# A change to a kernel

A Trainium2 kernel in Tile for eight cores. Each change is traced through the code before it is run; then its result is given, and at the end why.

## The inputs

From the reference program:

~~~python
kernel_name = 'mk_xattn_ffn_d1_seqx_r4_a789c2'
~~~

The reference program's inputs, by name, type and shape, before any split over the cores:

~~~text
x: bfloat16 [4, 512, 256]
ctx_1024: bfloat16 [4, 512, 256]
L0_xattn_Wq: bfloat16 [256, 256]
L0_xattn_bq: bfloat16 [256]
L0_xattn_Wo: bfloat16 [256, 256]
L0_xattn_bo: bfloat16 [256]
L0_ffn_gate_w: bfloat16 [8, 256]
L0_ffn_gate_b: bfloat16 [8]
L0_ffn_w1: bfloat16 [8, 256, 352]
L0_ffn_b1: bfloat16 [8, 352]
L0_ffn_w3: bfloat16 [8, 256, 352]
L0_ffn_b3: bfloat16 [8, 352]
L0_ffn_w2: bfloat16 [8, 352, 256]
L0_ffn_b2: bfloat16 [8, 256]
L0_ffn_sw1: bfloat16 [256, 352]
L0_ffn_sb1: bfloat16 [352]
L0_ffn_sw3: bfloat16 [256, 352]
L0_ffn_sb3: bfloat16 [352]
L0_ffn_sw2: bfloat16 [352, 256]
L0_ffn_sb2: bfloat16 [256]
~~~

## The kernel

This version passes the check below.

~~~python
from concourse import mybir
import concourse.bass as bass
from concourse.masks import make_identity
BF = mybir.dt.bfloat16
F32 = mybir.dt.float32
U32 = mybir.dt.uint32
I32 = mybir.dt.int32
AF = mybir.ActivationFunctionType
OP = mybir.AluOpType
AX = mybir.AxisListType
ENG = mybir.EngineType
EPS = 1e-5
NCH = 25
WARM = 5
GROUPS = [list(range(8))]
QLIM, KSCALE = 160.0, 0.4375
def input_shard_spec():
    return {
        "x": (("core_a", "core_b"), "hbm", None),
        "ctx_1024": (("core_a", "core_b"), None, None),
    }
def nosync(tc, a, b, why):
    tc.add_manual_dep(
        a.ins, b.ins.name,
        mybir.DependencyInfo(mybir.DependencyClass.NoSync, mybir.DependencyReason.DATA),
        reason=why,
    )
def kernel(tc, ins, outs):
    nc = tc.nc
    x, ctx = ins["x"], ins["ctx_1024"]
    Wq, bq, Wo, bo = (ins["L0_xattn_" + n] for n in ("Wq", "bq", "Wo", "bo"))
    P = {n: ins["L0_ffn_" + n] for n in ("gate_w", "gate_b", "w1", "b1", "w3", "b3", "w2", "b2", "sw1", "sb1", "sw3", "sb3", "sw2", "sb2")}
    out = outs[0]
    with (
        tc.sbuf_pool(name="cst", bufs=1) as cst,
        tc.sbuf_pool(name="wrk", bufs=2) as wrk,
        tc.psum_pool(name="ps", bufs=1) as ps,
    ):
        def T(shape, dt, name, pool=cst, **k):
            return pool.tile(shape, dt, name=name, **k)
        def SC(dt=F32):
            return scores.tile([128, 1024 if dt == F32 else 2048], dt, name="sc", tag="sc", bufs=2)
        def LB():
            return hidden.tile([128, 512], F32, name="lb", tag="lb", bufs=4)
        def FB(dt=F32):
            return ps.tile([128, 512 if dt == F32 else 1024], dt, name="fb", tag="fb", bufs=2)
        def MB(dt=F32):
            return ps.tile([128, 512 if dt == F32 else 1024], dt, name="mb", tag="mb", bufs=1)
        def OB(dt=F32):
            return ps.tile([128, 512 if dt == F32 else 1024], dt, name="ob", tag="ob", bufs=1)
        xs = T([128, 2, 256], BF, "xs")
        cx = T([128, 4, 256], BF, "cx")
        wq = T([128, 2, 256], BF, "wq")
        wo = T([128, 2, 256], BF, "wo")
        rq = T([2, 128], BF, "rq")
        rows = T([64, 128], BF, "rows")
        bob = T([128, 256], BF, "bob")
        gbb = T([128, 8], BF, "gbb")
        gw = T([8, 256], BF, "gw")
        b2a = T([128, 256], BF, "b2a")
        nc.scalar.dma_start(out=xs[:], in_=x[0].rearrange("(j p) d -> p j d", p=128))
        nc.sync.dma_start(out=cx[:], in_=ctx[0].rearrange("(j p) d -> p j d", p=128))
        nc.sync.dma_start(out=wq[:], in_=Wq[:, :].rearrange("(k p) d -> p k d", p=128))
        nc.sync.dma_start(out=rq[:], in_=bq[:].rearrange("(k p) -> k p", p=128))
        nc.scalar.preload_act_table_set("natural_log_exp_and_others")
        ident = T([128, 128], BF, "ident")
        make_identity(nc, ident[:])
        zero = T([128, 512], BF, "zero")
        nc.vector.memset(zero[:], 0.0)
        epst = T([128, 1], F32, "epst")
        nc.vector.memset(epst[:], EPS)
        mask = T([128, 8, 128], BF, "mask")
        nc.vector.memset(mask[:], 1.0)
        for hs in (0, 4):
            m = mask[:, hs:hs + 4, :]
            nc.gpsimd.affine_select(out=m, in_=m, compare_op=OP.is_ge, fill=0.0, base=-16 * hs,
                                    pattern=[[-16, 4], [0, 128]], channel_multiplier=1)
            nc.gpsimd.affine_select(out=m, in_=m, compare_op=OP.is_ge, fill=0.0, base=16 * hs + 15,
                                    pattern=[[16, 4], [0, 128]], channel_multiplier=-1)
        vaug = T([128, 4, 16, 17], BF, "vaug")
        nc.vector.memset(vaug[:, :, :, 16:17], 1.0)
        nc.vector.memset(rows[:], 0.0)
        nc.vector.memset(b2a[:], 0.0)
        ones = T([128, 128], BF, "ones")
        nc.vector.memset(ones[:], 1.0)
        ones16 = T([16, 128], BF, "ones16")
        nc.gpsimd.memset(ones16[:], 1.0)
        own = T([68, 4], BF, "own")
        nc.gpsimd.memset(own[:], 1.0)
        nc.gpsimd.affine_select(out=own[:], in_=own[:], compare_op=OP.is_ge, fill=0.0, base=0, pattern=[[-17, 4]], channel_multiplier=1)
        nc.gpsimd.affine_select(out=own[:], in_=own[:], compare_op=OP.is_ge, fill=0.0, base=16, pattern=[[17, 4]], channel_multiplier=-1)
        iota8 = T([128, 8], F32, "iota8")
        nc.gpsimd.iota(iota8[:], pattern=[[1, 8]], base=0, channel_multiplier=0, allow_small_or_imprecise_dtypes=True)
        w1 = T([128, 2, 3168], BF, "w1")
        w3 = T([128, 2, 3168], BF, "w3")
        w2 = T([128, NCH, 256], BF, "w2")
        nc.sync.dma_start(out=wo[:], in_=Wo[:, :].rearrange("(k p) d -> p k d", p=128))
        nc.sync.dma_start(out=bob[:], in_=bo[:].partition_broadcast(128))
        nc.sync.dma_start(out=gw[:], in_=P["gate_w"][:, :])
        for w, src in ((w1, "sw1"), (w3, "sw3")):
            nc.sync.dma_start(out=w[:, :, 2816:3168], in_=P[src][:, :].rearrange("(k p) h -> p k h", p=128))
        nc.sync.dma_start(out=rows[2:24, :], in_=P["b1"][:, :].flatten().rearrange("(c p) -> c p", p=128))
        nc.sync.dma_start(out=rows[24:26, :], in_=P["sb1"][0:256].rearrange("(c p) -> c p", p=128))
        nc.sync.dma_start(out=rows[26:27, 0:96], in_=P["sb1"][256:352].rearrange("(c p) -> c p", p=96))
        nc.sync.dma_start(out=rows[27:49, :], in_=P["b3"][:, :].flatten().rearrange("(c p) -> c p", p=128))
        nc.sync.dma_start(out=rows[49:51, :], in_=P["sb3"][0:256].rearrange("(c p) -> c p", p=128))
        nc.sync.dma_start(out=rows[51:52, 0:96], in_=P["sb3"][256:352].rearrange("(c p) -> c p", p=96))
        nc.sync.dma_start(out=gbb[:], in_=P["gate_b"][:].partition_broadcast(128))
        for e0 in (0, 2, 4, 6):
            for w, src in ((w1, "w1"), (w3, "w3")):
                for k in range(2):
                    nc.sync.dma_start(
                        out=w[:, k, e0 * 352:(e0 + 2) * 352].rearrange("p (e h) -> p e h", e=2),
                        in_=P[src][e0:e0 + 2, k * 128:(k + 1) * 128, :].rearrange("e p h -> p e h"),
                    )
        nc.sync.dma_start(out=w2[:, 22:24, :], in_=P["sw2"][0:256, :].rearrange("(c p) d -> p c d", p=128))
        nc.sync.dma_start(out=w2[0:96, 24, :], in_=P["sw2"][256:352, :])
        nc.sync.dma_start(out=b2a[0:8, :], in_=P["b2"][:, :])
        nc.sync.dma_start(out=b2a[8:9, :], in_=P["sb2"][:].unsqueeze(0))
        w2f = P["w2"][:, :, :].rearrange("e h d -> (e h) d")
        for a, b in ((0, 11), (11, 22)):
            nc.sync.dma_start(out=w2[:, a:b, :], in_=w2f[a * 128:b * 128, :].rearrange("(c p) d -> p c d", p=128))
        st = T([128, 2, 6], F32, "st")
        mv = T([128, 2, 2], F32, "mv")
        rstd = T([128, 2], F32, "rstd")
        xn = T([128, 2, 256], BF, "xn")
        xnT = [T([128, 2, 128], BF, f"xnT{j}") for j in range(2)]
        QT = [[T([128, 128], BF, f"QT{j}{c}") for c in range(2)] for j in range(2)]
        KT = [T([128, 512], BF, f"KT{c}") for c in range(2)]
        bqb = T([128, 2], BF, "bqb")
        bq32 = T([128, 2], F32, "bq32")
        Qb = [[[T([128, 4, 128], BF, f"Qb{j}{c}{h}") for h in range(2)] for c in range(2)] for j in range(2)]
        ctT = [T([128, 512], BF, f"ctT{k}") for k in range(2)]
        sqK = [T([128, 512], BF, f"sqK{c}") for c in range(2)]
        sqQ = [[T([128, 128], BF, f"sqQ{j}{c}") for c in range(2)] for j in range(2)]
        indK = T([128, 8], BF, "indK")
        gm = T([128, 1], F32, "gm")
        gf = T([128, 1], BF, "gf")
        gi = T([128, 1], I32, "gi")
        cB = T([128, 256], F32, "cB")
        xr = T([128, 2, 256], F32, "xr")
        U = [T([128, NCH, 128], BF, f"U{j}") for j in range(2)]
        H = [T([128, NCH, 128], BF, f"H{j}") for j in range(2)]
        rwp = [T([128, 128], BF, f"rwp{j}") for j in range(2)]
        x2 = [T([128, 256], F32, f"x2{j}") for j in range(2)]
        x2T = [T([128, 2, 128], BF, f"x2T{j}") for j in range(2)]
        rw = [T([128, 8], F32, f"rw{j}") for j in range(2)]
        rwT = [T([128, 128], BF, f"rwT{j}") for j in range(2)]
        biasT = T([128, 64], F32, "biasT")
        gwT = T([128, 2, 8], BF, "gwT")
        for j in range(2):
            nc.gpsimd.memset(U[j][:, 24, :], 0.0)
            nc.gpsimd.memset(rwp[j][:], 0.0)
            nc.gpsimd.memset(rwp[j][:, 8:9], 1.0)
        def xstats(j):
            nc.vector.bn_stats(st[:, j, :], xs[:, j, :])
        def xaggr(j):
            nc.vector.bn_aggr(mv[:, j, :], st[:, j, :])
        def xrstd(j):
            nc.scalar.activation(rstd[:, j:j + 1], mv[:, j, 1:2], AF.Ln, bias=epst[:])
            nc.scalar.activation(rstd[:, j:j + 1], rstd[:, j:j + 1], AF.Exp, scale=-0.5)
        def xnorm(j):
            nc.vector.tensor_scalar(xn[:, j, :], xs[:, j, :], mv[:, j, 0:1], rstd[:, j:j + 1], OP.subtract, OP.mult)
        def xtrans(j, bank=MB):
            p = bank(BF)
            for k in range(2):
                nc.tensor.transpose(p[:, k * 128:(k + 1) * 128], xn[:, j, k * 128:(k + 1) * 128], ident[:])
            nc.vector.tensor_copy(xnT[j][:].rearrange("p k t -> p (k t)"), p[:, 0:256])
        def qproj(j, c, pool):
            q = pool()
            for k in range(2):
                nc.tensor.matmul(q[:, 0:128], wq[:, k, c * 128:(c + 1) * 128], xnT[j][:, k, :], start=k == 0, stop=k == 1)
            nc.vector.tensor_scalar(QT[j][c][:], q[:, 0:128], bq32[:, c:c + 1], None, OP.add)
        def qmask(j, c, h, eng):
            eng.tensor_tensor(Qb[j][c][h][:], QT[j][c][:].unsqueeze(1).to_broadcast([128, 4, 128]),
                              mask[:, 4 * h:4 * h + 4, :], OP.mult)
        def kproj(c):
            kp = FB()
            for k in range(2):
                nc.tensor.matmul(kp[:], wq[:, k, c * 128:(c + 1) * 128], ctT[k][:], start=k == 0, stop=k == 1)
            return kp
        def vproj(t2, eng):
            vp = FB()
            for t in (2 * t2, 2 * t2 + 1):
                for k in range(2):
                    nc.tensor.matmul(vp[:, (t % 2) * 256:(t % 2) * 256 + 256], ctT[k][:, t * 128:(t + 1) * 128], wq[:, k, :], start=k == 0, stop=k == 1)
            (eng.copy if eng is nc.scalar else eng.tensor_copy)(
                vaug[:, 2 * t2:2 * t2 + 2, :, 0:16], vp[:].rearrange("p (t h d) -> p t h d", t=2, d=16))
        def gwt(bank):
            rps = bank(BF)
            for k in range(2):
                nc.tensor.transpose(rps[:, 8 * k:8 + 8 * k], gw[:, k * 128:(k + 1) * 128], ident[0:8, 0:8])
            nc.vector.tensor_copy(gwT[:], rps[:, 0:16].rearrange("p (k e) -> p k e", k=2))
        def biast(bank):
            rps = bank(BF)
            nc.tensor.transpose(rps[:, 0:64], rows[:], ident[0:64, 0:64])
            nc.vector.tensor_copy(biasT[:], rps[:, 0:64])
        def residual(bank):
            cbp = bank()
            for c in range(2):
                nc.tensor.matmul(cbp[:, 0:256], bqb[:, c:c + 1].to_broadcast([128, 128]), wo[:, c, :], start=c == 0, stop=c == 1)
            nc.vector.tensor_tensor(cB[:], cbp[:, 0:256], bob[:], OP.add)
            for j in range(2):
                nc.gpsimd.tensor_tensor(xr[:, j, :], xs[:, j, :], cB[:], OP.add)
        def guard_squares():
            for c in range(2):
                nc.vector.tensor_tensor(sqK[c][:], KT[c][:], KT[c][:], OP.mult)
                for j in range(2):
                    nc.vector.tensor_tensor(sqQ[j][c][:], QT[j][c][:], QT[j][c][:], OP.mult)
        def guard_flag(bank):
            gp = bank()
            for c in range(2):
                for t in range(4):
                    i = c * 4 + t
                    nc.tensor.matmul(gp[:, i * 8:(i + 1) * 8], sqK[c][:, t * 128:(t + 1) * 128], indK[:], start=True, stop=True)
                for j in range(2):
                    i = 8 + c * 2 + j
                    nc.tensor.matmul(gp[:, i * 8:(i + 1) * 8], sqQ[j][c][:], mask[:, :, 0], start=True, stop=True)
            nc.vector.tensor_reduce(gm[:], gp[:, 0:96], AX.X, OP.max)
            nc.vector.tensor_scalar(gf[:], gm[:], QLIM, None, OP.is_gt)
        def guard_sum(bank):
            gp = bank()
            nc.tensor.matmul(gp[:, 0:1], ones[:], gf[:], start=True, stop=True)
            nc.vector.tensor_copy(gi[:], gp[:, 0:1])
        att = {}
        def S(k):
            j, s, p2 = k // 8, (k % 8) // 2, k % 2
            c, h = s // 2, s % 2
            sc = SC()
            for i in range(2):
                t = 2 * p2 + i
                nc.tensor.matmul(sc[:, i * 512:(i + 1) * 512], KT[c][:, t * 128:(t + 1) * 128],
                                 Qb[j][c][h][:].rearrange("p h q -> p (h q)"), start=True, stop=True)
            att[k] = sc
        def E(k):
            j, s, p2 = k // 8, (k % 8) // 2, k % 2
            if p2 == 0:
                att["pt", j, s] = T([128, 4, 512], BF, "pt", wrk)
            pt = att["pt", j, s]
            nc.scalar.activation(pt[:, 2 * p2:2 * p2 + 2, :], att.pop(k)[:].rearrange("p (t n) -> p t n", t=2), AF.Exp, scale=0.25)
        def PV(k):
            j, s = k // 8, (k % 8) // 2
            if s == 0:
                att["o", j] = OB()
            ov = att["o", j][:, 0:272].rearrange("p (h d) -> p h d", d=17)
            pt = att.pop(("pt", j, s))
            for h in range(4):
                for t in range(4):
                    nc.tensor.matmul(ov[:, 4 * s + h, :], pt[:, t, h * 128:(h + 1) * 128], vaug[:, t, 4 * s + h, :],
                                     start=t == 0, stop=t == 3)
        def normalise(at, o):
            ov = o[:, 0:272].rearrange("p (h d) -> p h d", d=17)
            rs = T([128, 16], F32, "rs", wrk)
            nc.vector.reciprocal(rs[:], ov[:, :, 16])
            nc.vector.tensor_tensor(at[:].rearrange("p (h d) -> p h d", d=16), ov[:, :, 0:16],
                                    rs[:].unsqueeze(2).to_broadcast([128, 16, 16]), OP.mult)
        def finish_attention(j):
            at = att["at", j] = T([128, 256], BF, "at", wrk)
            normalise(at, att["o", j])
            with tc.If(unsafe > 0, preferred_fallthrough_block=False):
                mx = T([128, 16], F32, "mx", wrk)
                mb = T([128, 16], BF, "mb", wrk)
                mT = T([16, 128], BF, "mT", wrk)
                mm = T([16, 16, 128], BF, "mm", wrk)
                for h in range(16):
                    s = FB()
                    nc.tensor.matmul(s[:], Qb[j][h // 8][h // 4 % 2][:, h % 4, :], KT[h // 8][:], start=True, stop=True)
                    nc.vector.tensor_reduce(mx[:, h:h + 1], s[:], AX.X, OP.max)
                nc.vector.tensor_scalar(mb[:], mx[:], -1.0, None, OP.mult)
                tp = MB(BF)
                nc.tensor.transpose(tp[0:16, 0:128], mb[:], ident[:])
                nc.vector.tensor_copy(mT[:], tp[0:16, 0:128])
                nc.vector.tensor_tensor(mm[:], mT[:].unsqueeze(1).to_broadcast([16, 16, 128]),
                                        ident[0:16, 0:16].unsqueeze(2).to_broadcast([16, 16, 128]), OP.mult)
                o = OB()
                for s in range(4):
                    pm = T([128, 4, 512], BF, "pm", wrk, bufs=1)
                    wm = T([68, 4, 128], BF, "wm", wrk, bufs=1)
                    for t in range(4):
                        sc = FB()
                        nc.tensor.matmul(sc[:], KT[s // 2][:, t * 128:(t + 1) * 128],
                                         Qb[j][s // 2][s % 2][:].rearrange("p h q -> p (h q)"), start=True, stop=False)
                        nc.tensor.matmul(sc[:], ones16[:], mm[:, 4 * s:4 * s + 4, :].rearrange("p h q -> p (h q)"),
                                         start=False, stop=True)
                        nc.scalar.activation(pm[:, t, :], sc[:], AF.Exp, scale=0.25)
                    w = MB()
                    for t in range(4):
                        nc.tensor.matmul(w[0:68, :], vaug[:, t, 4 * s:4 * s + 4, :].rearrange("p h d -> p (h d)"), pm[:, t, :],
                                         start=t == 0, stop=t == 3)
                    nc.vector.tensor_tensor(wm[:], w[0:68, :].rearrange("p (h q) -> p h q", h=4),
                                            own[:].unsqueeze(2).to_broadcast([68, 4, 128]), OP.mult)
                    for h in range(4):
                        nc.tensor.matmul(o[:, 68 * s:68 * s + 68], wm[:, h, :], ident[0:68, 0:68], start=h == 0, stop=h == 3)
                normalise(at, o)
        def mid(j):
            def turn(dst, src):
                tp = MB(BF)
                for k in range(2):
                    nc.tensor.transpose(tp[:, k * 128:(k + 1) * 128], src[:, k * 128:(k + 1) * 128], ident[:])
                nc.vector.tensor_copy(dst[:].rearrange("p k t -> p (k t)"), tp[:, 0:256])
            at = att["at", j]
            aT = T([128, 2, 128], BF, "aT", wrk)
            turn(aT, at)
            yield "aT"
            op = MB()
            for k in range(2):
                nc.tensor.matmul(op[:, 0:256], aT[:, k, :], wo[:, k, :], start=k == 0, stop=k == 1)
            nc.vector.tensor_tensor(x2[j][:], op[:, 0:256], xr[:, j, :], OP.add)
            s2 = T([128, 6], F32, "s2", wrk)
            m2 = T([128, 2], F32, "m2", wrk)
            r2 = T([128, 1], F32, "r2", wrk)
            nc.vector.bn_stats(s2[:], x2[j][:])
            nc.vector.bn_aggr(m2[:], s2[:])
            yield "x2"
            nc.scalar.activation(r2[:], m2[:, 1:2], AF.Ln, bias=epst[:])
            att["exp"] = nc.scalar.activation(r2[:], r2[:], AF.Exp, scale=-0.5)
            yield "r2"
            x2n = T([128, 256], BF, "x2n", wrk)
            nc.vector.tensor_scalar(x2n[:], x2[j][:], m2[:, 0:1], r2[:], OP.subtract, OP.mult)
            xf = T([128, 256], F32, "xf", wrk)
            xl = T([128, 256], BF, "xl", wrk)
            xlT = T([128, 2, 128], BF, "xlT", wrk)
            nc.gpsimd.tensor_scalar(xf[:], x2[j][:], m2[:, 0:1], r2[:], OP.subtract, OP.mult)
            nc.gpsimd.tensor_tensor(xl[:], xf[:], x2n[:], OP.subtract)
            yield "x2n"
            turn(x2T[j], x2n)
            yield "x2T"
            turn(xlT, xl)
            yield "xlT"
            lg = MB()
            for n, (v, k) in enumerate([(v, k) for v in (x2T[j], xlT) for k in range(2)]):
                nc.tensor.matmul(lg[:, 0:8], v[:, k, :], gwT[:, k, :], start=n == 0, stop=n == 3)
            nm = T([128, 1], F32, "nm", wrk)
            ex = T([128, 8], F32, "ex", wrk)
            se = T([128, 1], F32, "se", wrk)
            sm = T([128, 8], F32, "sm", wrk)
            bi = T([128, 8], F32, "bi", wrk)
            t8 = T([128, 8], F32, "t8", wrk)
            i8 = T([128, 8], U32, "i8", wrk)
            f2 = T([128, 2], F32, "f2", wrk)
            r0 = T([128, 8], F32, "r0", wrk)
            nc.vector.tensor_reduce(nm[:], lg[:, 0:8], AX.X, OP.max, negate=True)
            yield "logits"
            if j == 0:
                nc.scalar.activation(ex[:], lg[:, 0:8], AF.Exp, bias=nm[:], accum_out=se[:])
                yield "ex"
            else:
                th = T([128, 8], F32, "th", wrk)
                nh = T([128, 1], F32, "nh", wrk)
                nc.vector.tensor_scalar(nh[:], nm[:], 0.5, None, OP.mult)
                a = nc.scalar.activation(th[:], lg[:, 0:8], AF.Tanh, bias=nh[:], scale=0.5)
                nosync(tc, a, att["exp"], "tanh table after the exps")
                yield "ex"
                nc.vector.tensor_scalar(ex[:], th[:], -1.0, 1.0, OP.mult, OP.add)
                yield
                nc.vector.reciprocal(ex[:], ex[:])
                yield
                nc.vector.scalar_tensor_tensor(ex[:], th[:], 1.0, ex[:], OP.add, OP.mult)
                yield
                nc.vector.tensor_reduce(se[:], ex[:], AX.X, OP.add)
                yield
            nc.vector.reciprocal(se[:], se[:])
            yield
            nc.vector.tensor_scalar(sm[:], ex[:], se[:], None, OP.mult)
            yield
            nc.vector.tensor_tensor(bi[:], sm[:], gbb[:], OP.add)
            yield
            nc.vector.max(t8[:], bi[:])
            yield
            nc.vector.max_index(i8[:], t8[:], bi[:])
            yield
            nc.vector.tensor_copy(f2[:], i8[:, 0:2])
            yield
            nc.vector.scalar_tensor_tensor(r0[:], iota8[:], f2[:, 0:1], sm[:], OP.is_equal, OP.mult)
            nc.vector.scalar_tensor_tensor(rw[j][:], iota8[:], f2[:, 1:2], sm[:], OP.is_equal, OP.mult)
            yield
            nc.vector.tensor_tensor(rw[j][:], rw[j][:], r0[:], OP.add)
            yield
            nc.vector.tensor_copy(rwp[j][:, 0:8], rw[j][:])
            yield
            tp = MB(BF)
            nc.tensor.transpose(tp[:, 0:128], rwp[j][:], ident[:])
            nc.vector.tensor_copy(rwT[j][:], tp[:, 0:128])
            att["rw"] = 1
            yield "rw"
        tails = []
        class Unit:
            def __init__(self, j, cs):
                self.j, self.cs = j, [(i, c, 96 if c == 24 else 128) for i, c in enumerate(cs)]
            def mm(self, bank, fold=False):
                self.b, self.a, self.fold = bank(), bank(), fold
                n, c0 = len(self.cs), self.cs[0][1]
                for wt, f in ((w3, self.b), (w1, self.a)):
                    pre = fold and wt is w1
                    if pre:
                        nc.tensor.matmul(f[:, 0:n * 128], rows[:], ident[0:64, 2 + c0:2 + c0 + n].unsqueeze(2).to_broadcast([64, n, 128]),
                                         start=True, stop=False)
                    for i, c, m in self.cs:
                        for k in range(2):
                            nc.tensor.matmul(f[0:m, i * 128:(i + 1) * 128], wt[:, k, c * 128:c * 128 + m],
                                             x2T[self.j][:, k, :], start=k == 0 and not pre,
                                             stop=k == 1 and (not pre or i == n - 1))
            def bias(self, eng):
                n = len(self.cs)
                self.tb = T([128, 4, 128], BF, "tb", wrk, bufs=6)
                for i, c, m in self.cs:
                    b, b3c = self.b[0:m, i * 128:(i + 1) * 128], biasT[0:m, 27 + c:28 + c]
                    if eng == "act":
                        nc.scalar.activation(self.tb[0:m, i, :], b, AF.Identity, bias=b3c)
                    else:
                        nc.vector.tensor_scalar(self.tb[0:m, i, :], b, b3c, None, OP.add)
            def prod(self):
                n, c0 = len(self.cs), self.cs[0][1]
                if self.fold:
                    nc.vector.tensor_tensor(U[self.j][:, c0:c0 + n, :], self.a[:, 0:n * 128].rearrange("p (c t) -> p c t", t=128),
                                            self.tb[:, 0:n, :], OP.mult)
                    return
                for i, c, m in self.cs:
                    nc.vector.scalar_tensor_tensor(U[self.j][0:m, c, :], self.a[0:m, i * 128:(i + 1) * 128], biasT[0:m, 2 + c:3 + c],
                                                   self.tb[0:m, i, :], OP.add, OP.mult)
        def silu(j, c0, c1):
            a = nc.scalar.activation(H[j][:, c0:c1, :], U[j][:, c0:c1, :], AF.Silu)
            nosync(tc, a, att["exp"], "silu table after the exps")
        cuts = {352 * e // 128: (352 * e % 128, i) for i, e in enumerate((1, 2, 3, 5, 6, 7))}
        w2lo = T([128, 6, 256], BF, "w2lo")
        w2hi = T([128, 6, 256], BF, "w2hi")
        def split_w2():
            for c, (r, i) in cuts.items():
                nc.gpsimd.affine_select(out=w2lo[:, i, :], in_=w2[:, c, :], compare_op=OP.is_ge, fill=0.0,
                                        base=r - 1, pattern=[[0, 256]], channel_multiplier=-1)
                nc.gpsimd.affine_select(out=w2hi[:, i, :], in_=w2[:, c, :], compare_op=OP.is_ge, fill=0.0,
                                        base=-r, pattern=[[0, 256]], channel_multiplier=1)
        fin = [T([128, 256], BF, f"fin{j}") for j in range(2)]
        def layer2(j, banks):
            z = MB()
            for c in (22, 23, 24):
                m = 96 if c == 24 else 128
                nc.tensor.matmul(z[:, 0:256], H[j][0:m, c, :], w2[0:m, c, :], start=c == 22, stop=False)
            nc.tensor.matmul(z[:, 0:256], rwT[j][:], b2a[:], start=False, stop=True)
            acc = T([128, 256], F32, "acc", wrk)
            nc.vector.tensor_tensor(acc[:], z[:, 0:256], x2[j][:], OP.add)
            yield
            for e in range(8):
                oe = banks[e % len(banks)]()
                lo, hi = 352 * e, 352 * (e + 1)
                parts = []
                for c in range(lo // 128, (hi + 127) // 128):
                    w = w2[:, c, :]
                    if c in cuts:
                        w = (w2hi if c * 128 < lo else w2lo)[:, cuts[c][1], :]
                    parts.append((c, w))
                oo = oe[:, 0:256]
                for n, (c, w) in enumerate(parts):
                    nc.tensor.matmul(oo, H[j][:, c, :], w, start=n == 0, stop=n == len(parts) - 1)
                nc.vector.scalar_tensor_tensor(fin[j][:] if e == 7 else acc[:], oo, rw[j][:, e:e + 1], acc[:], OP.mult, OP.add)
                yield
        every = [T([128, 8, 256], BF, f"every{j}") for j in range(2)]
        def send(j, fin):
            with tc.collective(replica_groups=GROUPS, shared_outs=[every[j][:]], sems=1) as cc:
                (recv,) = cc.sems
                cc.remote_dma_broadcast_einops(every[j][:], fin[:], remote_sem=recv, repeat="R p f -> S p R f")
                cc.wait_inc(recv, 16, acquire=[every[j][:]])
            nc.sync.dma_start(out=out[:].flatten_outer_dims().rearrange("(r j p) d -> p j r d", j=2, p=128)[:, j], in_=every[j][:])
        def run(g, n=1000):
            for _ in range(n):
                if next(g, "end") == "end":
                    return
        def until(g, mark):
            for m in g:
                if m == mark:
                    return
        ordered = tc.manual_schedule(engines={ENG.PE, ENG.Activation, ENG.DVE})
        ordered.__enter__()
        scores_pool = tc.psum_pool(name="scores", bufs=1)
        scores = scores_pool.__enter__()
        junk = SC()
        for i in range(WARM):
            nc.tensor.matmul(junk[:, 0:512], zero[:, 0:128], zero[:], start=True, stop=True)
        xstats(0)
        xaggr(0)
        ctp = [OB(BF), FB(BF)]
        for k in range(2):
            for t in range(4):
                nc.tensor.transpose(ctp[k][:, t * 128:(t + 1) * 128], cx[:, t, k * 128:(k + 1) * 128], ident[:])
        nc.scalar.copy(ctT[0][:], ctp[0][:, 0:512])
        nc.vector.tensor_copy(ctT[1][:], ctp[1][:, 0:512])
        xrstd(0)
        xstats(1)
        kp0 = kproj(0)
        xnorm(0)
        xtrans(0)
        nc.scalar.copy(KT[0][:], kp0[:])
        bp = OB(BF)
        nc.tensor.transpose(bp[:, 0:2], rq[:], ident[0:2, 0:2])
        xaggr(1)
        xrstd(1)
        nc.vector.tensor_copy(bq32[:], bp[:, 0:2])
        nc.vector.tensor_copy(bqb[:], bp[:, 0:2])
        qproj(0, 0, MB)
        qmask(0, 0, 0, nc.vector)
        kp1 = kproj(1)
        nc.scalar.copy(KT[1][:], kp1[:])
        vproj(0, nc.scalar)
        S(0)
        S(1)
        xnorm(1)
        qmask(0, 0, 1, nc.vector)
        E(0)
        E(1)
        vproj(1, nc.vector)
        qproj(0, 1, MB)
        xtrans(1, OB)
        qmask(0, 1, 0, nc.vector)
        S(2)
        E(2)
        S(3)
        E(3)
        qproj(1, 0, MB)
        qmask(1, 0, 0, nc.vector)
        qmask(1, 0, 1, nc.gpsimd)
        PV(1)
        S(4)
        E(4)
        qmask(0, 1, 1, nc.vector)
        qproj(1, 1, FB)
        qmask(1, 1, 0, nc.gpsimd)
        qmask(1, 1, 1, nc.gpsimd)
        S(5)
        E(5)
        nc.vector.tensor_scalar(indK[:], mask[:, :, 0], KSCALE, None, OP.mult)
        guard_squares()
        PV(3)
        residual(FB)
        S(6)
        E(6)
        guard_flag(MB)
        S(7)
        E(7)
        guard_sum(FB)
        PV(5)
        gwt(FB)
        S(8)
        E(8)
        biast(MB)
        unsafe = nc.values_load(gi[0:1, 0:1], engines=[ENG.PE, ENG.DVE, ENG.Activation], min_val=0, max_val=128)
        PV(7)
        S(9)
        E(9)
        finish_attention(0)
        m0 = mid(0)
        S(10)
        E(10)
        until(m0, "aT")
        until(m0, "x2")
        S(11)
        until(m0, "r2")
        E(11)
        PV(9)
        S(12)
        E(12)
        until(m0, "x2n")
        until(m0, "x2T")
        S(13)
        E(13)
        A = [Unit(0, cs) for cs in [(0, 1), (2, 3), (4, 5), (6, 7, 8), (9, 10, 11), (12, 13, 14), (15, 16, 17), (18, 19), (20, 21), (22, 23)]]
        A.append(Unit(0, (24,)))
        B = [Unit(1, cs) for cs in [(0, 1, 2), (3, 4, 5), (6, 7, 8), (9, 10, 11), (12, 13, 14), (15, 16, 17), (18, 19), (20, 21), (22, 23), (24,)]]
        A[0].mm(FB)
        A[0].bias("dve")
        S(14)
        E(14)
        PV(11)
        A[0].prod()
        A[1].mm(FB)
        A[1].bias("dve")
        S(15)
        E(15)
        A[1].prod()
        PV(13)
        until(m0, "xlT")
        until(m0, "logits")
        until(m0, "ex")
        A[2].mm(FB)
        PV(15)
        finish_attention(1)
        ordered.__exit__(None, None, None)
        scores_pool.__exit__(None, None, None)
        hidden_pool = tc.psum_pool(name="hidden", bufs=1)
        hidden = hidden_pool.__enter__()
        m1 = mid(1)
        with tc.high_priority():
            until(m1, "x2T")
        banks = [LB, LB, FB]
        nb = [0]
        def L1(u, fold=False):
            u.mm(banks[nb[0] % 3], fold)
            nb[0] += 1
            u.bias("act")
            u.prod()
        A[2].bias("act")
        A[2].prod()
        L1(A[3], True)
        L1(A[4], True)
        with tc.high_priority():
            run(m0)
        L1(A[5], True)
        L1(A[6], True)
        with tc.high_priority():
            run(m1)
        split_w2()
        for u in A[7:]:
            L1(u)
        l2a = layer2(0, (OB, MB))
        l2b = layer2(1, (OB, MB))
        silu(0, 22, 25)
        silu(0, 0, 6)
        L1(B[0])
        L1(B[1])
        silu(0, 6, 12)
        run(l2a, 2)
        L1(B[2])
        silu(0, 12, 17)
        L1(B[3])
        run(l2a, 2)
        silu(0, 17, 22)
        L1(B[8])
        L1(B[9])
        L1(B[4])
        run(l2a, 2)
        silu(1, 22, 25)
        silu(1, 0, 6)
        L1(B[5])
        run(l2a, 1)
        L1(B[6])
        silu(1, 6, 12)
        L1(B[7])
        run(l2a)
        silu(1, 12, 17)
        silu(1, 17, 22)
        run(l2b)
        hidden_pool.__exit__(None, None, None)
        send(0, fin[0])
        send(1, fin[1])
~~~

## The check

Each version is built for the chip and then run in the instruction-level simulator with its race detector on. The run must end, and the outputs must be finite and agree with the reference within bounds. A version can fail by a data race, a semaphore race, a deadlock, NaN or inf, wrong values, a read of memory that it has not written, or a refusal by the build. The simulator fills memory that was never written with NaN and refuses most reads of bytes that still belong to an earlier tile. Tile gives a tile its slot at its first write; tiles of one tag take their slots in the order in which the code first writes them, while other ready work may be reordered; a deadlock over slots is found when the kernel is built.

## Change 1, to the kernel above

~~~diff
--- before.py
+++ after.py
@@ -235,7 +235,7 @@
         def E(k):
             j, s, p2 = k // 8, (k % 8) // 2, k % 2
             if p2 == 0:
-                att["pt", j, s] = T([128, 4, 512], BF, "pt", wrk)
+                att["pt", j, s] = T([128, 4, 512], BF, "pt", wrk, bufs=3)
             pt = att["pt", j, s]
             nc.scalar.activation(pt[:, 2 * p2:2 * p2 + 2, :], att.pop(k)[:].rearrange("p (t n) -> p t n", t=2), AF.Exp, scale=0.25)
         def PV(k):
@@ -263,7 +263,7 @@
                 mT = T([16, 128], BF, "mT", wrk)
                 mm = T([16, 16, 128], BF, "mm", wrk)
                 for h in range(16):
-                    s = FB()
+                    s = MB()
                     nc.tensor.matmul(s[:], Qb[j][h // 8][h // 4 % 2][:, h % 4, :], KT[h // 8][:], start=True, stop=True)
                     nc.vector.tensor_reduce(mx[:, h:h + 1], s[:], AX.X, OP.max)
                 nc.vector.tensor_scalar(mb[:], mx[:], -1.0, None, OP.mult)
@@ -277,7 +277,7 @@
                     pm = T([128, 4, 512], BF, "pm", wrk, bufs=1)
                     wm = T([68, 4, 128], BF, "wm", wrk, bufs=1)
                     for t in range(4):
-                        sc = FB()
+                        sc = MB()
                         nc.tensor.matmul(sc[:], KT[s // 2][:, t * 128:(t + 1) * 128],
                                          Qb[j][s // 2][s % 2][:].rearrange("p h q -> p (h q)"), start=True, stop=False)
                         nc.tensor.matmul(sc[:], ones16[:], mm[:, 4 * s:4 * s + 4, :].rearrange("p h q -> p (h q)"),
@@ -387,22 +387,28 @@
         class Unit:
             def __init__(self, j, cs):
                 self.j, self.cs = j, [(i, c, 96 if c == 24 else 128) for i, c in enumerate(cs)]
+            def half(self, f, wt, pre):
+                n, c0 = len(self.cs), self.cs[0][1]
+                if pre:
+                    nc.tensor.matmul(f[:, 0:n * 128], rows[:], ident[0:64, 2 + c0:2 + c0 + n].unsqueeze(2).to_broadcast([64, n, 128]),
+                                     start=True, stop=False)
+                for i, c, m in self.cs:
+                    for k in range(2):
+                        nc.tensor.matmul(f[0:m, i * 128:(i + 1) * 128], wt[:, k, c * 128:c * 128 + m],
+                                         x2T[self.j][:, k, :], start=k == 0 and not pre,
+                                         stop=k == 1 and (not pre or i == n - 1))
+            def mb(self, bank):
+                self.b = bank()
+                self.half(self.b, w3, False)
+            def ma(self, bank, fold=False):
+                self.a, self.fold = bank(), fold
+                self.half(self.a, w1, fold)
             def mm(self, bank, fold=False):
-                self.b, self.a, self.fold = bank(), bank(), fold
-                n, c0 = len(self.cs), self.cs[0][1]
-                for wt, f in ((w3, self.b), (w1, self.a)):
-                    pre = fold and wt is w1
-                    if pre:
-                        nc.tensor.matmul(f[:, 0:n * 128], rows[:], ident[0:64, 2 + c0:2 + c0 + n].unsqueeze(2).to_broadcast([64, n, 128]),
-                                         start=True, stop=False)
-                    for i, c, m in self.cs:
-                        for k in range(2):
-                            nc.tensor.matmul(f[0:m, i * 128:(i + 1) * 128], wt[:, k, c * 128:c * 128 + m],
-                                             x2T[self.j][:, k, :], start=k == 0 and not pre,
-                                             stop=k == 1 and (not pre or i == n - 1))
+                self.mb(bank)
+                self.ma(bank, fold)
             def bias(self, eng):
                 n = len(self.cs)
-                self.tb = T([128, 4, 128], BF, "tb", wrk, bufs=6)
+                self.tb = T([128, 3, 128], BF, "tb", wrk, bufs=8)
                 for i, c, m in self.cs:
                     b, b3c = self.b[0:m, i * 128:(i + 1) * 128], biasT[0:m, 27 + c:28 + c]
                     if eng == "act":
@@ -548,70 +554,86 @@
         E(9)
         finish_attention(0)
         m0 = mid(0)
+        until(m0, "aT")
         S(10)
         E(10)
-        until(m0, "aT")
         until(m0, "x2")
         S(11)
-        until(m0, "r2")
         E(11)
         PV(9)
         S(12)
+        until(m0, "r2")
         E(12)
         until(m0, "x2n")
-        until(m0, "x2T")
         S(13)
         E(13)
-        A = [Unit(0, cs) for cs in [(0, 1), (2, 3), (4, 5), (6, 7, 8), (9, 10, 11), (12, 13, 14), (15, 16, 17), (18, 19), (20, 21), (22, 23)]]
-        A.append(Unit(0, (24,)))
+        until(m0, "x2T")
+        S(14)
+        E(14)
+        A = [Unit(0, cs) for cs in [(c, c + 1) for c in range(0, 24, 2)] + [(24,)]]
         B = [Unit(1, cs) for cs in [(0, 1, 2), (3, 4, 5), (6, 7, 8), (9, 10, 11), (12, 13, 14), (15, 16, 17), (18, 19), (20, 21), (22, 23), (24,)]]
         A[0].mm(FB)
         A[0].bias("dve")
-        S(14)
-        E(14)
         PV(11)
         A[0].prod()
+        S(15)
+        E(15)
         A[1].mm(FB)
         A[1].bias("dve")
-        S(15)
-        E(15)
         A[1].prod()
         PV(13)
         until(m0, "xlT")
         until(m0, "logits")
         until(m0, "ex")
         A[2].mm(FB)
+        A[2].bias("dve")
         PV(15)
         finish_attention(1)
-        ordered.__exit__(None, None, None)
+        m1 = mid(1)
         scores_pool.__exit__(None, None, None)
         hidden_pool = tc.psum_pool(name="hidden", bufs=1)
         hidden = hidden_pool.__enter__()
-        m1 = mid(1)
-        with tc.high_priority():
-            until(m1, "x2T")
+        A[3].mm(LB)
+        A[3].bias("act")
+        A[2].prod()
+        A[4].mb(LB)
+        until(m1, "aT")
+        A[4].ma(LB)
+        A[4].bias("act")
+        run(m0, 3)
+        A[5].mb(FB)
+        until(m1, "x2")
+        A[3].prod()
+        A[5].ma(FB)
+        A[5].bias("act")
+        A[6].mm(LB)
+        until(m1, "r2")
+        A[4].prod()
+        until(m1, "x2n")
+        A[6].bias("act")
+        A[5].prod()
+        A[7].mb(LB)
+        until(m1, "x2T")
+        ordered.__exit__(None, None, None)
         banks = [LB, LB, FB]
         nb = [0]
+        A[7].ma(LB)
+        A[7].bias("act")
+        A[7].prod()
         def L1(u, fold=False):
             u.mm(banks[nb[0] % 3], fold)
             nb[0] += 1
             u.bias("act")
             u.prod()
-        A[2].bias("act")
-        A[2].prod()
-        L1(A[3], True)
-        L1(A[4], True)
         with tc.high_priority():
             run(m0)
-        L1(A[5], True)
-        L1(A[6], True)
-        with tc.high_priority():
             run(m1)
+        A[6].prod()
         split_w2()
-        for u in A[7:]:
+        for u in A[8:]:
             L1(u)
         l2a = layer2(0, (OB, MB))
-        l2b = layer2(1, (OB, MB))
+        l2b = layer2(1, (OB, MB, FB, FB))
         silu(0, 22, 25)
         silu(0, 0, 6)
         L1(B[0])
~~~

### Trace

1. Hunks in order.
 - `E`: tag "pt" goes from the pool's 2 buffers to 3 (4096 B each).
 - `finish_attention`, inside the `If`: score tiles `s` and `sc` move from `FB` (2 banks) to `MB` (1 bank).
 - `Unit`: `mm` is split into `half`, `mb`, `ma`; `tb` becomes [128, 3, 128] with 8 buffers.
 - Main sequence: `mid(0)` steps and `S`/`E` are reordered; A becomes 12 pairs plus `(24,)`; `A[2].bias` moves to DVE before the second `If`; the scores pool closes and `hidden` opens inside `ordered`; `A[3]` to `A[7].mb` and `mid(1)` up to "x2T" become manually ordered; no caller folds any more.
 - `l2b` takes banks `(OB, MB, FB, FB)`.

2. Space. pt grows by 4096 B per partition. tb was 6*1024 = 6144 B and is 8*768 = 6144 B. A rough sum gives about 119 KB for cst and 42 KB for wrk, far below the 208 KiB that the Trainium skill's SBUF page calls usable on trn2. PSUM: fb 2, mb 1, ob 1 banks, with scores 2*4 KiB = 4 banks, later replaced by `hidden` with 4 tiles of 2 KiB. The total is 8 banks both times, if `hidden` opens after scores closes; the lines do that.

3. Does any unit exceed the smaller `tb`? A has at most 2 chunks and B at most 3. `self.tb[0:m, i, :]` reaches i = 2. It fits.

4. pt lifetime. pt(1,1) is written by E(10), E(11); pt(1,2) by E(12), E(13); pt(1,3) by E(14). PV(9) is issued before E(12), so pt(1,0) is gone. At E(14) exactly three are live, matching `bufs=3`; PV(11) comes after. Earlier, E(4) writes pt(0,2) after PV(1). No wait closes on itself.

5. Scores slots: S(k) needs E(k-2). The new ACT order is E(11), the r2 pair, E(12), E(13), E(14), E(15). S(14) on PE waits for E(12), which stands behind r2. r2 waits for DVE `bn_aggr` of `m2`, which waits for the `op` matmuls, issued on PE before S(11). The x2T transposes stand on PE after S(13) and before S(14); they need DVE `x2n`, which needs r2. r2 does not depend on S(13). Acyclic.

6. Are `x2T` bytes written before `A[0].mm(FB)`? `until(m0, "x2T")` precedes S(14) and `A[0].mm`, and the copy into `x2T[0]` is in it. `biasT` is written by `biast(MB)` after E(8). Both hold.

7. FB slots in the ordered region. `gwt(FB)` is read out early. A[0] takes both; `A[0].bias` and `A[0].prod` on DVE free them before A[1] waits, and neither DVE operation waits on A[1]. A[1] to A[2] is the same. After `A[2].bias("dve")` only `A[2].a` is held, across the second `If`; its `A[2].prod()` stands after the `If`.
 The question is whether the branch needs that bank. Its tiles are now `s = MB()`, `tp = MB(BF)`, `sc = MB()`, `w = MB()`, `o = OB()`. None takes FB, so the held slot does not block it.

8. MB inside the branch, one buffer. On entry to the second branch the last MB tile is `lg`, read by the `nm` reduce and by the `ex` activation, both issued earlier. In the branch, 16 trips alternate a PE matmul and a DVE reduce; then `tp`, copied to `mT`; then per s four `sc`, each drained by the ACT exp, then `w`, drained into `wm`. No two MB tiles need to be live at once: `w` begins after the fourth exp. `o` in OB lives across all s while `att["o", j]` was already read by `normalise`. The first branch enters with `biast`'s tile already copied out. Closed.
 The accumulation pair in `sc` (start, then stop) has no other group in that bank between.

9. Hidden banks. A[3] takes LB tiles 1 and 2 on banks that scores used. Its PE matmuls wait for E(14) and E(15), which ACT issues before the `If`. A[4].mb takes tile 3, A[4].ma tile 4. `A[6].mm` takes tiles 5 and 6 and needs two free slots, which A[3].b (freed by the ACT bias) and A[3].a (freed by `A[3].prod()`, DVE, before A[6] in program order) can give. With A[4].b (ACT bias done) and A[4].a (freed by `A[4].prod()`) released too, A[7].mb, tile 7, and A[7].ma, tile 8, find free slots. Then A[6].a stays held until `A[6].prod()`, written before A[8] asks for more.
 FB: A[5].mb takes A[2].b's old slot; A[5].ma takes A[2].a's, freed by `A[2].prod()`.

10. Cross-engine order in that stretch. DVE: A[2].prod, aT copy, three m0 steps, x2 work, A[3].prod, A[4].prod, x2n, A[5].prod, x2T copy. ACT: A[3].bias, A[4].bias, A[5].bias, r2, A[6].bias. PE: A[3], A[4].mb, aT transposes, A[4].ma, A[5].mb, op, A[5].ma, A[6], A[7].mb, x2T transposes. DVE x2 needs op; op needs the aT copy and A[5].mb's slot, which A[2].prod freed earlier. r2 needs x2's `m2`; x2n needs r2. Every wait points to an earlier line in program order, so no cycle forms.

11. `run(m0, 3)`: m0 stands after "ex", so the three steps are reciprocal of `se`, `sm` and `bi`, all DVE, none with PSUM. MB order then is m1 aT, m1 op, m1 x2T, m0 rw, m1 xlT, m1 lg, m1 rw; `run(m0)` comes before `run(m1)`, and each tile has its reader next. wrk tags such as "sm" and "xl" get one tile per j, within 2 buffers.

12. Values without folding. `prod` uses `biasT[0:m, 2 + c:3 + c]` for b1, and rows 2 to 26 hold b1 and sb1; `bias` uses column 27 + c for b3. `half` keeps start at k == 0 and stop at k == 1; each group finishes before the next `start` in that bank, so the bank-wide clearing of written bits in the Trainium skill's PSUM page hurts no open group. With m = 96, only partitions 0 to 95 are read, and U[24] was zeroed first.
 Coverage: c = 0 to 23 in pairs plus 24. A[0] to A[7] are explicit and `A[8:]` is the rest; A[6].prod (c 12, 13) precedes `silu(0, 12, 17)`.

13. Attributes: `self.fold` is set in `ma`, and each unit runs `ma` before `prod`. Method `mb` and attribute `b` do not collide. `att["exp"]` holds m1's Exp before m1's tanh and before every silu.

14. `l2b`: z in MB, then e = 0 OB, 1 MB, 2 and 3 FB, repeating. FB's last L1 user has its bias and prod written before `run(l2b)`, and each `oe` is read by the following DVE operation. Closed.

15. Closing a pool and opening another inside the manual schedule is the one builder behaviour the lines do not settle; scores was itself opened inside it. The riskiest access is A[3]'s matmul into former scores banks, closed by E(15) standing earlier on ACT. Next is the held `A[2].a` across the branch, closed by `sc = MB()`. No fault found; the forecast is a pass.

Verdict before the run: it passes the check (chance of passing: 86 in 100).

### Result

The version passed the check.

## Why change 1 passed

A near version deadlocked:

~~~text
concourse.bass_interp.DeadlockException: Deadlock detected!
Tile fb_866 (needed by I-861, BassTileConditionalBlock from kernel.py::260) is waiting for a slot of tag 'fb' (without tag= or offset=, a tile's tag is its name) of pool 'ps' (bufs=2); only 1 of that tag's slots is held (by fb_833), but this control-flow block can't start until as many are free as its body uses.
If the tiles on a line above must be live at the same time, raise bufs= for their tag or give some of them another tag.
Core 0, ins I-1040, InstMatmult from kernel.py::397 deadlocked waiting for instruction I-861, BassTileConditionalBlock from kernel.py::260 to start in instruction I-1040
[cut]
~~~

From that version to this one:

~~~diff
--- before.py
+++ after.py
@@ -264,5 +264,5 @@
                 mm = T([16, 16, 128], BF, "mm", wrk)
                 for h in range(16):
-                    s = FB()
+                    s = MB()
                     nc.tensor.matmul(s[:], Qb[j][h // 8][h // 4 % 2][:, h % 4, :], KT[h // 8][:], start=True, stop=True)
                     nc.vector.tensor_reduce(mx[:, h:h + 1], s[:], AX.X, OP.max)
@@ -278,5 +278,5 @@
                     wm = T([68, 4, 128], BF, "wm", wrk, bufs=1)
                     for t in range(4):
-                        sc = FB()
+                        sc = MB()
                         nc.tensor.matmul(sc[:], KT[s // 2][:, t * 128:(t + 1) * 128],
                                          Qb[j][s // 2][s % 2][:].rearrange("p h q -> p (h q)"), start=True, stop=False)
~~~

The easiest break is the second `If`, in `finish_attention(1)`. Before it, `A[2].mm(FB)` fills both `fb` slots and `A[2].bias("dve")` releases `self.b`. `self.a` stays held until `A[2].prod()`, which now stands after the `If` and inside `ordered`, so on DVE it comes behind the block.

The near version wrote `s = FB()` and `sc = FB()` in the block. The deciding rule comes from its message: a control-flow block "can't start until as many are free as its body uses". The message shows `bufs=2` and one slot held by `fb_833`, likely `A[2].a`. The block waited for `A[2].prod()`, and that waited behind the block. I-1040, likely a matmul of a later unit, then waited for I-861.

Here `s = MB()` and `sc = MB()` leave the body with no `fb` tile. It needs the one `mb` slot and the one `ob` slot. The last `mb` tile is `lg`, whose readers (the `nm` reduce and the `ex` activation) are written before the block. `att["o", j]` is read by `normalise` before it.

The kernel before the change also held both `fb` slots there, with `FB()` in the block. Likely protection: its `A[2].bias("act")` and `A[2].prod()` came after `ordered.__exit__`, so they could be scheduled before the block.

On a chip. No chip run of this version is shown, and a pass in the simulator leaves that open.

The trace in hindsight. Steps 7 and 8 decided it: the held `A[2].a` across the branch, the branch taking no `FB`, and the single `mb` slot being free on entry. They did not state the rule that the whole block waits for its slots; the message supplies it.

Step 10 is false in "A[5].mb's slot, which A[2].prod freed earlier": `A[5].mb(FB)` takes the slot of `A[2].b`, released by `A[2].bias("dve")`, as step 9's own account of that old slot implies. `A[2].prod()` releases `A[2].a`, which `A[5].ma` takes. The conclusion of step 10 stands.

The pass settles step 15's doubt about closing one PSUM pool and opening another inside the manual schedule.

To carry over. When a manual schedule moves a tile's last reader behind an `If`, count the slots of each tag that tiles first written in the block's body take (at most `bufs`) and check that as many can be free before the block starts, without help from instructions ordered after it.
